# A change to a kernel

A Trainium2 kernel in Tile. Each change is traced through the code before it is run; then its result is given, and at the end why.

## The inputs

The reference program's inputs, by name, type and shape:

~~~text
L0_attn_u: float32 [4, 1024, 128]
L0_attn_A_log: float32 [128, 16]
L0_attn_W_x: float32 [96, 128]
L0_attn_W_dt: float32 [128, 64]
L0_attn_b_dt: float32 [128]
L0_attn_D_param: float32 [128]
L0_ffn_w_router: float32 [8, 128]
L0_ffn_w_up: float32 [8, 512, 128]
L0_ffn_b_up: float32 [8, 512]
L0_ffn_w_down: float32 [8, 128, 512]
L0_ffn_b_down: float32 [8, 128]
L1_attn_w_lin: float32 [496, 128]
L1_ffn_Wqkv: float32 [6, 128, 3072]
L1_ffn_q_scale: float32 [6, 64]
L1_ffn_k_scale: float32 [6, 64]
L1_ffn_Wo: float32 [6, 1024, 128]
L1_ffn_ln_g: float32 [6, 128]
L1_ffn_ln_b: float32 [6, 128]
L1_ffn_W1: float32 [6, 128, 682]
L1_ffn_b1: float32 [6, 682]
L1_ffn_W2: float32 [6, 341, 128]
L1_ffn_b2: float32 [6, 128]
~~~

## The kernel

This version passes the check below. Parts that the changes do not touch are left out, as marked.

~~~python
from contextlib import ExitStack
import numpy as np
import concourse.bass as bass
import concourse.tile as tile
from concourse import mybir
from concourse.masks import make_identity
from concourse._compat import with_exitstack
F32 = mybir.dt.float32
BF16 = mybir.dt.bfloat16
I32 = mybir.dt.int32
AF = mybir.ActivationFunctionType
ALU = mybir.AluOpType
AX = mybir.AxisListType
PSUM = bass.MemoryType.PSUM
P = 128
NB, SEQ, D = 4, 1024, 128
TPB = SEQ // P
BLK = 512
BPB = SEQ // BLK
STATE, RANK = 16, 64
NEXP, UP = 8, 512
SUB = 256
MAXT = 2 * TPB + NEXP - 1
NUC = UP // P
CH, CK, CR = 16, 31, 8
PADL = CK - 1
DEPTH, HEADS, DH, WIN = 6, 16, 64, 32
PRE = 3 * WIN
COLS = PRE + SEQ + 2 * WIN + 2
NBLK = NB * BPB
INNER = HEADS * DH
# ... lines 32 to 45 left out
class Late:
    space = PSUM
    def __init__(self, bank, make=lambda ap: ap):
        self.bank, self.make = bank, make
    def then(self, f):
        return Late(self.bank, lambda ap: f(self.make(ap)))
    def __getitem__(self, key):
        return self.then(lambda ap: ap[key])
    def rearrange(self, *a, **k):
        return self.then(lambda ap: ap.rearrange(*a, **k))
    def to_broadcast(self, shape):
        return self.then(lambda ap: ap.to_broadcast(shape))
    def model(self):
        return self.make(self.bank.like)
    @property
    def shape(self):
        return self.model().shape
# ... lines 63 to 81 stand in the diff
        n *= k
    return n
def extent(ap, flat):
# ... lines 85 to 91 left out
    for st, n in dims[1:]:
        if st:
            part, have = bits, 1
            while have < n:
                more = min(have, n - have)
# ... lines 97 to 103 left out
        out |= bits << (st * k)
    return out
class Order:
# ... lines 107 to 120 stand in the diff
        out = kw.get("out", args[0] if args else None)
        ins = [a for a in list(args) + list(kw.values()) if a is not out]
        ins = [a.ap if isinstance(a, bass.IndirectOffsetOnAxis) else a for a in ins]
        ins = [a for a in ins if isinstance(a, (Late, bass.AP))]
        if op == "matmul" and kw.get("start") is False:
            ins = ins + [out]
# ... lines 127 to 132 stand in the diff
        u.calls.append((op, args, kw))
        first = len(u.calls) == 1
        if self.forced is None:
# ... lines 136 to 138 left out
        elif first:
            u.cost, u.lag = self.forced, self.LAG[engine]
        func = next((a for a in args if isinstance(a, AF)), None)
        if func is not None:
            u.table = self.TABLE.get(str(func).split(".")[-1])
        if engine == "vector":
            u.both = not any(self.in_psum(a) for a in ins + [out]) and (
                len([a for a in ins if free_size(a) > 1]) > 1
            )
        for a in ins:
# ... lines 149 to 155 stand in the diff
    def touch(self, u, a, write):
        if isinstance(a, Late):
            b = a.bank
            if not b.writes:
                u.banks.append(b)
# ... lines 161 to 188 left out
        if v is not u and v.index not in u.before:
            u.before[v.index] = v
            v.after.append((u, read))
    def length(self, engine, op, out, ins, kw):
# ... lines 193 to 210 left out
        if op == "indirect_dma_start":
            side = kw["out"] if kw["out_offset"] is None else kw["in_"]
# ... lines 213 to 215 left out
        wide = [v for v in views if any(st == 0 for st, _ in list(v.ap)[1:])]
        return 0.18 + n * (1.7e-3 if wide or op == "tensor_scalar" else 2.12e-3), 0.08
    def arrange(self):
        units = self.units
        for u in units:
            u.left = len(u.before)
# ... lines 222 to 236 stand in the diff
                for u in line:
                    if u.index >= oldest + self.AHEAD:
                        continue
# ... lines 240 to 246 stand in the diff
                        t = max(t, clock["gpsimd"])
                    elif e == "gpsimd":
                        t = max(t, locked)
                    if u.table and u.table != table:
                        t += 1.28
                    found.append((t, u))
                if not found:
                    continue
                limit = min(t for t, _ in found) + self.NEAR[e]
                t, u = min((f for f in found if f[0] <= limit), key=lambda f: f[1].index)
# ... lines 257 to 263 stand in the diff
            if u.table:
                table = u.table
            clock[e] = t + u.cost
            if u.both:
                locked = clock[e]
            u.end = clock[e] + u.lag
            if e == "sync":
# ... lines 271 to 276 stand in the diff
            result.append((t, u))
# ... lines 278 to 283 stand in the diff
                if v.engine != e:
                    v.ready = max(v.ready, (u.end if read else clock[e]) + 0.08)
                elif read and e != "tensor":
                    v.ready = max(v.ready, u.end + 0.03)
                v.left -= 1
                if not v.left:
                    ready[v.engine].append(v)
        self.units = [u for _, u in result]
        self.times = [t for t, _ in result]
        return max(u.end for u in self.units)
# ... lines 294 to 301 left out
class Taker:
    def __init__(self, order, engine):
        self.order, self.engine = order, engine
    def __getattr__(self, op):
        return lambda *args, **kw: self.order.take(self.engine, op, args, kw)
class Together:
    def __init__(self, order, cost):
        self.order, self.cost = order, cost
# ... lines 310 to 315 stand in the diff
        self.order.open = self.order.forced = None
class Rings:
    def __init__(self, ctx, tc):
        self.pool = ctx.enter_context(tc.tile_pool(name="sb", bufs=1))
        self.held, self.turn = {}, {}
    def tile(self, shape, dt, name, tag=None, bufs=1):
        tag = tag or name
        n = int(np.prod(shape[1:]))
        ring = self.held.setdefault(tag, [])
        if len(ring) < bufs:
            ring.append(self.pool.tile([P, n], dt, tag=f"{tag}_{len(ring)}", name=f"{tag}_{len(ring)}"))
        k = self.turn[tag] = self.turn.get(tag, -1) + 1
        flat = ring[k % len(ring)][: shape[0], :n]
        if len(shape) == 2:
            return flat
        names = "abcd"[: len(shape) - 1]
        sizes = dict(zip(names[1:], shape[2:]))
        return flat.rearrange(f"p ({' '.join(names)}) -> p {' '.join(names)}", **sizes)
@with_exitstack
# ... lines 335 to 345 stand in the diff
        c.nc.give()
MAMBA, CONV = 60.0, 59.0
ALL, CHOSEN = 66.0, 145.0
def merge(jobs):
    done = [0.0] * len(jobs)
    live = list(range(len(jobs)))
    while live:
        k = min(live, key=lambda k: done[k] / jobs[k][1])
        cost = next(jobs[k][0], None)
        if cost is None:
            live.remove(k)
        else:
            done[k] += cost
class Common:
    def __init__(self, ctx, tc, io, out):
        self.io = io
        psum = ctx.enter_context(tc.tile_pool(name="q", bufs=1, space=PSUM))
        banks = [psum.tile([P, 512], F32, name=f"bank{k}") for k in range(7)]
        self.nc = nc = Order(tc.nc, banks)
        self.dma = dma = nc.sync.dma_start
        self.uin = io["u"].rearrange("b (t p) d -> p b t d", p=P)
        self.uout = out.rearrange("b (t p) d -> p b t d", p=P)
        self.sb = const = Rings(ctx, tc)
        dram = ctx.enter_context(tc.tile_pool(name="dram", bufs=1, space=bass.MemoryType.DRAM))
        self.dram = dram
        self.kept = [dram.tile([P, 4, D], F32, name=f"kept{k}") for k in range(NBLK)]
        self.rows = [dram.tile([PADL + SEQ, D], F32, name=f"rows{b}") for b in range(NB)]
# ... lines 373 to 379 left out
        self.x, self.hs = {}, {}
# ... lines 381 to 386 left out
        self.a_neg = const.tile([P, STATE], F32, name="a_neg")
        dma(out=self.wx, in_=io["W_xT"][:, :RANK])
# ... lines 389 to 424 left out
        for rows in self.rows:
# ... lines 426 to 430 left out
        for listed in self.listed:
            dma(
                out=listed.rearrange("(i p) d -> p i d", p=P),
                in_=zero[:, None, :].to_broadcast([P, MAXT, D]),
            )
    def load(self, k):
        b, j = divmod(k, BPB)
# ... lines 438 to 444 stand in the diff
    def inverse_root(self, dst, v, y):
        nc = self.nc
        e = self.sb.tile(list(v.shape), F32, "ne", tag=f"ne{v.shape[1]}", bufs=4)
        nc.vector.tensor_scalar(y.bitcast(I32), v.bitcast(I32), -0.5, MAGIC, ALU.mult, ALU.add)
        for k in range(3):
            nc.vector.tensor_tensor(out=e, in0=y, in1=v, op=ALU.mult)
            nc.vector.scalar_tensor_tensor(e, e, -0.5, y, ALU.mult, ALU.mult)
            nc.vector.scalar_tensor_tensor(dst if k == 2 else y, e, 1.5, y, ALU.add, ALU.mult)
    def layernorm(self, dst, src, n):
        nc = self.nc
        sb = self.sb
        st = sb.tile([P, n, 6], F32, "st", bufs=5)
        mean = sb.tile([P, n], F32, "mean", bufs=6)
        rs = sb.tile([P, n], F32, "rs", bufs=6)
        w = self.tiny()
        mv = w[:, : 2 * n].rearrange("p (g k) -> p g k", k=2)
        for g in range(n):
            nc.vector.bn_stats(out=st[:, g, :], in_=src[:, g, :])
            nc.vector.bn_aggr(out=mv[:, g, :], in_=st[:, g, :])
# ... lines 464 to 480 stand in the diff
                    dst[:, g, :],
                    src[:, g, :],
                    AF.Identity,
                    bias=mean[:, g : g + 1],
                    scale=rs[:, g : g + 1],
                )
    def transpose4(self, name, pieces):
        ps = self.bank(name)
        v = ps.rearrange("p (g f) -> p g f", g=4)
        with self.nc.together(0.11 * len(pieces)):
            for g, piece in enumerate(pieces):
                p, m = piece.shape
                self.nc.tensor.transpose(v[:m, g, :p], piece, self.ident[:p, :p])
        return v
    def norm(self, x, name, tag):
        xn = self.sb.tile([P, 4, D], F32, f"{name}_xn", tag=tag)
        self.layernorm(xn, x, 4)
        return xn
    def turned(self, xn, name):
# ... lines 500 to 520 stand in the diff
        pr = self.bank("pr")
        nc.tensor.matmul(pr[:RANK, :], self.wx, uT, start=True, stop=True)
        nc.scalar.copy(dtr, pr[:RANK, :])
        pb = self.bank("pb")
        nc.tensor.matmul(
            pb, self.wbc.rearrange("p k n -> p (k n)"), uT, start=True, stop=True
# ... lines 527 to 536 left out
        nc.scalar.activation(ex, pz, AF.Abs, bias=self.bdt)
        nc.scalar.activation(ex, ex, AF.Exp, scale=-1.0)
# ... lines 539 to 544 left out
        nc.gpsimd.tensor_tensor(out=dt, in0=dt, in1=y, op=ALU.add)
        nc.gpsimd.tensor_tensor(out=dtu, in0=dt, in1=uT, op=ALU.mult)
        yield 6
        def spread(n, name):
            ps = self.bank(name)
            nc.tensor.matmul(
                ps, self.sel[:, n : n + 1].to_broadcast([P, P]), parts, start=True, stop=True
# ... lines 552 to 566 stand in the diff
            nc.vector.tensor_tensor(
                out=hc, in0=spread(STATE + n, "csel"), in1=h, op=ALU.mult
            )
            if n:
                nc.gpsimd.tensor_tensor(out=y, in0=y, in1=hc, op=ALU.add)
            yield 2.5
# ... lines 573 to 579 stand in the diff
    def route(self, ks):
        nc = self.nc
        n = 4 * len(ks)
        full, row = [P, n, NEXP], [P, n]
        def tile(name, shape):
            flat = self.sb.tile([P, 8 * int(np.prod(shape[1:])) // n], F32, name, tag="e" + name)
            flat = flat[:, : int(np.prod(shape[1:]))]
            if len(shape) == 2:
                return flat
            return flat.rearrange("p (a b) -> p a b", b=shape[2])
        xn = self.sb.tile([P, 8, D], F32, "exn")
        lg = tile("lg", full)
        for i, k in enumerate(ks):
            part = xn[:, 4 * i : 4 * i + 4, :]
            self.layernorm(part, self.x[k], 4)
            yield 4
            xT = self.sb.tile([P, BLK], F32, "eT")
# ... lines 597 to 630 left out
        for i, dst in enumerate((gates, lg)):
# ... lines 632 to 637 left out
    def biases(self, i, gT, gates):
        nc = self.nc
        ps = self.transpose4("gTp", [gates[:, 4 * i + g, :] for g in range(4)])
# ... lines 641 to 643 left out
        with nc.together(0.9):
            for g in range(4):
                nc.tensor.matmul(
                    pa[:, g, :], gT[:NEXP, g * P : (g + 1) * P], self.bdn, start=True, stop=True
                )
        self.biased = pa
    def all_experts(self, k):
# ... lines 651 to 660 stand in the diff
        def up(sub, w):
            hg = []
            for i in range(NUC // 2):
                pu = self.bank("pu").rearrange("p (u f) -> p u f", u=2)
                h = self.sb.tile([P, 2, SUB], F32, "ehg", bufs=4)
                with nc.together(0.88):
# ... lines 667 to 680 left out
        def down(e, sub, w, hg):
            ts = slice(2 * sub, 2 * sub + 2)
            pd = self.bank("pdn")[:, : 2 * D].rearrange("p (g f) -> p g f", g=2)
            with nc.together(1.85):
                for g in range(2):
                    for uc in range(NUC):
                        nc.tensor.matmul(
                            pd[:, g, :],
                            hg[uc // 2][:, uc % 2, g * P : (g + 1) * P],
                            w[:, UP + uc * D : UP + (uc + 1) * D],
# ... lines 691 to 697 stand in the diff
            nc.gpsimd.tensor_tensor(out=acc[:, ts, :], in0=acc[:, ts, :], in1=ye, op=ALU.add)
            yield 1.5
        last = None
        for i in range(2 * NEXP):
            e, sub = divmod(i, 2)
            if sub == 0:
                w = ahead.pop(0)
            for cost, hg in up(sub, w):
                yield cost
            if i == 0:
                yield from self.biases(0, xn[:, :4, :].rearrange("p g f -> p (g f)"), gates)
                nc.scalar.copy(acc, self.biased)
# ... lines 710 to 717 stand in the diff
        self.layernorm(yn, acc, 4)
        nc.gpsimd.tensor_tensor(out=x, in0=x, in1=yn, op=ALU.add)
        yield 4
    def chosen_experts(self, ks):
        nc, dma = self.nc, self.dma
        n = 4 * len(ks)
        nt = 2 * n + NEXP - 1
# ... lines 725 to 727 left out
        def tile(name, shape, dt=F32):
            return self.sb.tile(shape, dt, name, tag="e" + name)
        def at(idx):
            return bass.IndirectOffsetOnAxis(ap=idx, axis=0)
        yield from self.route(ks)
        xn, _, lg, hot, gates, wgt = self.routed
# ... lines 734 to 738 left out
        with nc.together(1.2):
# ... lines 740 to 751 left out
            for t in range(n):
                nc.tensor.matmul(
                    count[:, w : w + NEXP],
                    self.ones,
                    flat[:, t * NEXP : (t + 1) * NEXP],
                    start=t == 0,
                    stop=t == n - 1,
# ... lines 759 to 765 stand in the diff
            in0=count[:, w : w + NEXP][:, :, None].to_broadcast(square),
            in1=self.steps[:, None, :NEXP].to_broadcast(square),
            op=ALU.is_gt,
        )
        nc.vector.tensor_reduce(out=tiles, in_=more, op=ALU.add, axis=AX.X)
        nc.vector.tensor_tensor_scan(ends, self.one8, tiles, 0.0, ALU.mult, ALU.add)
        nc.vector.tensor_tensor(out=starts, in0=ends, in1=tiles, op=ALU.subtract)
        nc.vector.scalar_tensor_tensor(
            lg, starts[:, None, :].to_broadcast(full), float(P), before, ALU.mult, ALU.add
        )
        places = tile("places", [P, 2, n])
        idx = tile("idx", [P, 2, n], I32)
        for i in range(2):
# ... lines 779 to 786 stand in the diff
            in0=self.steps[:, NEXP : NEXP + nt][:, :, None].to_broadcast(wide),
            in1=ends[:, None, : NEXP - 1].to_broadcast(wide),
            op=ALU.is_ge,
        )
        nc.vector.tensor_reduce(out=whose, in_=past, op=ALU.add, axis=AX.X)
        nc.vector.tensor_scalar(
            widx, whose, float(P), self.steps[:, NEXP + MAXT :], ALU.mult, ALU.add
        )
        yield 3
        for t in range(n):
            for i in range(2):
                nc.gpsimd.indirect_dma_start(
                    out=listed[:, :],
                    out_offset=at(idx[:, i, t : t + 1]),
                    in_=xn[:, t, :],
                    in_offset=None,
# ... lines 803 to 809 stand in the diff
            xs = self.sb.tile([P, D], F32, "exs", bufs=2)
            dma(out=xs, in_=listed[i * P : (i + 1) * P, :])
            return w, xs
        def down(i, w, hg):
            pd = self.bank("pdn")[:, :D]
            with nc.together(0.92):
                for u in range(NUC):
                    nc.tensor.matmul(
                        pd,
                        hg[:, u, :],
                        w[:, UP + u * D : UP + (u + 1) * D],
# ... lines 821 to 830 stand in the diff
            px = self.bank("pxs")[:, :P]
            nc.tensor.transpose(px, xs, self.ident)
            xT = self.sb.tile([P, P], F32, "exsT", bufs=2)
            nc.scalar.copy(xT, px)
            yield 1
            pu = self.bank("pu").rearrange("p (u f) -> p u f", u=NUC)
            with nc.together(0.92):
# ... lines 838 to 841 left out
            hg = self.sb.tile([P, NUC, P], F32, "ehg", bufs=4)
            for u in range(NUC):
                nc.scalar.activation(
                    hg[:, u, :], pu[:, u, :], AF.Gelu, bias=w[:, 2 * UP + u : 2 * UP + u + 1]
                )
            yield 2
# ... lines 848 to 855 stand in the diff
        for i, k in enumerate(ks):
            yield from self.biases(i, self.sb.tile([P, BLK], F32, "eT"), gates)
            acc = self.biased
# ... lines 859 to 865 stand in the diff
                    nc.vector.scalar_tensor_tensor(
                        acc[:, g, :], yk, wgt[:, j, t : t + 1], acc[:, g, :], ALU.mult, ALU.add
                    )
            yn = xn[:, :4, :]
            self.layernorm(yn, acc, 4)
            nc.gpsimd.tensor_tensor(out=self.x[k], in0=self.x[k], in1=yn, op=ALU.add)
            yield 5
    def conv(self, k):
        nc, dma = self.nc, self.dma
# ... lines 875 to 880 stand in the diff
        dma(out=rows[r0 : r0 + BLK, :].rearrange("(g p) d -> p g d", p=P), in_=xn)
        yield 4
        xT = self.sb.tile([P, BLK], F32, "cxT")
# ... lines 884 to 894 stand in the diff
                    in_=bass.AP(first.tensor, first.offset, [[D, P], [1, (k1 - k0) * D]]),
                )
                near.append(piece)
            pw = self.bank("pw")
            nc.tensor.matmul(
                pw[:, : CH * CK], xT[:, g * P : (g + 1) * P], self.wl, start=True, stop=True
# ... lines 901 to 930 left out
            for k0, k1 in ((0, 8), (8, CK - half)):
                nc.gpsimd.tensor_tensor(
# ... lines 933 to 935 left out
                    op=ALU.add,
                )
            nc.vector.tensor_reduce(
# ... lines 939 to 961 stand in the diff
        (slice(0, half), h[:half, PRE + c0 : PRE + c0 + n]),
        (slice(half, P), h[half:, PRE + c0 + 1 : PRE + c0 + 1 + n]),
    ]
class Transformer:
    def __init__(self, ctx, c):
        self.c, self.nc, self.io = c, c.nc, c.io
        one = self.sb = c.sb
        self.mask = one.tile([P, 2, 64], BF16, name="mask")
        self.identb = one.tile([P, P], BF16, name="identb")
        self.lng = one.tile([P, DEPTH], F32, name="lng")
        self.lnb = one.tile([P, DEPTH], F32, name="lnb")
        self.b1 = one.tile([P, 2, 3, DEPTH], F32, name="b1")
        self.b2 = one.tile([P, DEPTH], F32, name="b2")
        self.maskf = one.tile([P, 2, 64], F32, name="maskf", tag="exsT", bufs=2)
        self.wvod = [c.dram.tile([P, 2, 8, D], F32, name=f"wvod{l}") for l in range(DEPTH)]
        self.rotd = [c.dram.tile([P, TPB, 4, DH], F32, name=f"rotd{l}") for l in range(DEPTH)]
        self.w, self.rot = {}, {}
    def prepare(self):
        nc, dma, io, c = self.nc, self.c.dma, self.io, self.c
# ... lines 981 to 985 left out
        ):
            dma(out=t, in_=io[k])
        nc.gpsimd.tensor_copy(self.mask, self.maskf)
        nc.gpsimd.tensor_copy(self.identb, c.ident)
        for g in range(2):
# ... lines 991 to 1037 stand in the diff
            w = self.sb.tile([P, INNER], F32, f"wqk{s}")
            self.c.dma(out=w, in_=self.io["Wqkv"][l, :, s * INNER : (s + 1) * INNER])
            self.w["qk", s] = w
    def load_rot(self, i, l, t):
        rot = self.sb.tile([P, 4, DH], F32, "rot", bufs=3)
        self.c.dma(out=rot, in_=self.rotd[l][:, t])
        self.rot[i] = rot
    def load_vo(self, l):
        w = self.sb.tile([P, 2, INNER // P, D], F32, "wvo")
        self.c.dma(out=w, in_=self.wvod[l])
        self.w["vo"] = w
    def load_ffn(self, l):
        dma, io = self.c.dma, self.io
        w1 = self.sb.tile([P, 2 * DI], F32, "w1")
        w2 = self.sb.tile([P, 3, D], F32, "w2")
        dma(out=w1, in_=io["W1"][l])
        dma(out=w2[:, :2, :], in_=io["W2"][l, : 2 * P].rearrange("(k p) d -> p k d", p=P))
        dma(out=w2[: DI - 2 * P, 2, :], in_=io["W2"][l, 2 * P :])
        self.w["ffn"] = w1, w2
    def project(self, i, b, t):
        nc, c = self.nc, self.c
        lhs = c.hs[b][0][:, PRE + t * P : PRE + (t + 1) * P]
        full, half = [P, HEADS, DH], [P, HEADS // 2, DH]
        rs = []
        rot = self.rot.pop(i)
        w = c.tiny()
        ss = w[:, :32]
        for s in range(2):
            r = self.sb.tile(full, F32, "r", tag=f"r{s}", bufs=2)
            rb = self.sb.tile(full, F32, "rb", bufs=2)
            for j in range(2):
                hd = slice(8 * j, 8 * j + 8)
                ps = c.bank("qk")
                nc.tensor.matmul(
# ... lines 1072 to 1078 stand in the diff
                    out=r[:, hd, :], in0=pv, in1=cos.to_broadcast(half), op=ALU.mult
                )
                nc.vector.tensor_tensor(
                    out=rb[:, hd, :].rearrange("p h (k d) -> p h k d", k=2),
                    in0=swapped(ps),
                    in1=sin.rearrange("p (k d) -> p k d", k=2)[:, None].to_broadcast(
# ... lines 1085 to 1110 left out
    def turn(self, rs, kT):
# ... lines 1112 to 1122 left out
    def scores(self, t, qT, kT):
# ... lines 1124 to 1126 left out
        with nc.together(2.0):
# ... lines 1128 to 1131 left out
            for a in range(8):
                for g in range(4):
                    for e in range(2):
                        rows = slice(e * 64, (e + 1) * 64)
# ... lines 1136 to 1145 left out
        at = self.sb.tile([P, 8, 2, 2 * WIN], F32, "at", bufs=2)
# ... lines 1147 to 1162 left out
        return at
    def windows(self, b, t, chunks):
        nc, c = self.nc, self.c
        px = c.bank("px").rearrange("p (g f) -> p g f", f=P)
        with nc.together(0.11 * len(chunks)):
# ... lines 1168 to 1182 stand in the diff
            with nc.together(0.45):
                for a in range(4):
                    nc.tensor.transpose(
                        pt[:, a, :], at[:, 4 * j + a].rearrange("p e k -> p (e k)"), c.ident
                    )
            nc.scalar.copy(aT[:, 4 * j : 4 * j + 4, :], pt)
        yield xw
        zT = self.sb.tile([P, 2, 4, 8, WIN], F32, "zT")
        for j in range(2):
            pz = [c.bank("z").rearrange("p (g a q) -> p g a q", g=2, a=8) for e in range(2)]
            with nc.together(0.97):
                for i in range(2):
                    g = 2 * j + i
                    for e in range(2):
                        rows = slice(e * 64, (e + 1) * 64)
# ... lines 1198 to 1210 left out
        py = c.bank("py")
# ... lines 1212 to 1222 left out
        for (rows, src), (_, dst) in zip(halves(h0, t * P, P), halves(h1, t * P, P)):
# ... lines 1224 to 1230 left out
        ps = c.transpose4("fT", [h1[:, c0 + g * P : c0 + (g + 1) * P] for g in range(4)])
        xn = self.sb.tile([P, 4, D], F32, "fxn")
# ... lines 1233 to 1258 left out
        py = c.bank("fy")
        for k, (u0, m) in enumerate(DI_CHUNKS):
            nc.tensor.matmul(py, w2[:m, k, :], prods[k][:m], start=k == 0, stop=k == 2)
        for (rows, src), (_, dst) in zip(halves(h1, j * BLK, BLK), halves(h0, j * BLK, BLK)):
# ... lines 1263 to 1265 left out
    def output(self, b, j):
        nc, c = self.nc, self.c
        h0 = c.hs[b][0]
        half = P // 2
        ps = [c.bank("t_b")[:, : 4 * half].rearrange("p (g f) -> p g f", g=4) for e in range(2)]
# ... lines 1271 to 1274 left out
        yn = self.sb.tile([P, 4, D], F32, "t_yn", tag="fxn")
# ... lines 1276 to 1279 left out
        c.dma(out=xs, in_=c.kept[b * BPB + j])
        nc.gpsimd.tensor_tensor(out=yn, in0=yn, in1=xs, op=ALU.add)
        c.dma(out=c.uout[:, b, 4 * j : 4 * j + 4, :], in_=yn)
    def run(self):
        c = self.c
        tiles = [(b, l, t) for b in range(NB) for l in range(DEPTH) for t in range(TPB)]
        per = DEPTH * TPB
        projected = {}
        def table(i):
# ... lines 1289 to 1291 left out
        def ahead(i):
            table(i + 1)
            if i < len(tiles):
                b, l, t = tiles[i]
                if i == 0:
                    self.load_qk(0)
                projected[i] = self.project(i, b, t)
# ... lines 1299 to 1313 stand in the diff
        self.load_vo(0)
        self.load_ffn(0)
        kT = self.keys(None)
        at = xw = None
        coming = going = None
        for i in range(len(tiles) + 4):
# ... lines 1320 to 1325 left out
            if 0 < i <= len(tiles):
                bm, lm, tm = tiles[i - 1]
                mixing = self.mix(bm, tm, at, xw if tm else None)
                xw = next(mixing)
# ... lines 1330 to 1333 left out
            if i < len(tiles):
                at = self.scores(t, qT, kT)
# ... lines 1336 to 1363 left out
class Line:
    def __init__(self, jobs, share):
        self.jobs, self.share = list(jobs), share
        self.steps, self.done = None, 0.0
    def time(self, t):
        whole = int(t)
        k = whole % 4
        upto = sum(self.share[:k]) + self.share[k] * (t - whole)
        return (whole - k) + upto * 4 / sum(self.share)
    def advance(self, i, part):
        while self.jobs:
            (stage, total), k, first, last = self.jobs[0]
            now = i + part
            if now <= first:
                return
            if self.steps is None:
                self.steps, self.done = stage(k), 0.0
            a, z = self.time(first), self.time(last)
            due = total * (self.time(now) - a) / (z - a)
            while now >= last or self.done < due:
                cost = next(self.steps, None)
                if cost is None:
                    self.jobs.pop(0)
                    self.steps = None
                    break
                self.done += cost
            else:
                return
def rotary():
    f = np.float32
    half = np.arange(0, DH, 2, dtype=f)
# ... lines 1395 to 1400 left out
    rows = []
# ... lines 1402 to 1410 left out
    first = ok & ((np.arange(P)[:, None] >= WIN) | (j >= WIN))
    return np.where(np.stack([first, ok], 1), np.float32(0.0), np.float32(-BIG)).astype(np.float32)
def steps():
    rows = np.concatenate([np.arange(NEXP) * P, np.arange(MAXT)])
    rows = np.broadcast_to(rows, (P, NEXP + MAXT))
# ... lines 1416 to 1461 left out
    given = layouts({k: np.asarray(v) for k, v in inputs.items()})
    arrays = {f"in_{k}": a for k, a in given.items()}
    io = {
        k: nc.dram_tensor(f"in_{k}", a.shape, mybir.dt.from_np(a.dtype), kind="ExternalInput").ap()
        for k, a in given.items()
    }
# ... lines 1468 to 1472 left out
~~~

## The check

Each version is built for the chip and then run in the instruction-level simulator with its race detector on. The run must end, and the outputs must be finite and agree with the reference within bounds. A version can fail by a data race, a semaphore race, a deadlock, NaN or inf, wrong values, a read of memory that it has not written, or a refusal by the build. The simulator fills memory that was never written with NaN and refuses most reads of bytes that still belong to an earlier tile. Tile gives a tile its slot at its first write; tiles of one tag take their slots in the order in which the code first writes them, while other ready work may be reordered; a deadlock over slots is found when the kernel is built.

## Change 1, to the kernel above

~~~diff
--- before.py
+++ after.py
@@ -63,19 +63,20 @@
     def real(self):
         return self.make(self.bank.ap)
 class Bank:
-    def __init__(self, like):
+    def __init__(self, like, name):
+        self.name = name
         self.like, self.ap, self.left, self.writes, self.reads = like, None, 0, [], []
 class Unit:
     __slots__ = (
         "engine", "calls", "cost", "lag", "before", "after", "banks", "uses", "left", "ready",
-        "end", "index", "table", "both", "given",
+        "end", "index", "table", "both", "given", "side",
     )
     def __init__(self, engine, index):
         self.engine, self.index = engine, index
         self.calls, self.cost, self.lag = [], 0.0, 0.0
         self.before, self.after, self.banks, self.uses = {}, [], [], []
         self.left, self.ready, self.end = 0, 0.0, 0.0
-        self.table, self.both, self.given = None, False, False
+        self.table, self.both, self.given, self.side = None, False, False, False
 def free_size(ap):
     n = 1
     for _, k in list(ap.ap)[1:]:
@@ -107,14 +108,15 @@
     AHEAD = 500
     LAG = {"tensor": 0.20, "vector": 0.10, "scalar": 0.12, "gpsimd": 0.08, "sync": 0.0}
     NEAR = {"tensor": 0.05, "vector": 0.05, "scalar": 0.25, "gpsimd": 0.40, "sync": 1.0}
+    MOST = {"qk": 3}
     TABLE = {"Exp": "exp", "Gelu": "gelu", "Ln": "ln"}
     def __init__(self, nc, banks):
         self.nc, self.free = nc, [(0.0, k) for k in range(len(banks))]
         self.psum, self.units, self.seen, self.open = banks, [], {}, None
         for name in self.LAG:
             setattr(self, name, Taker(self, name))
-    def bank(self):
-        return Late(Bank(self.psum[0]))
+    def bank(self, name):
+        return Late(Bank(self.psum[0], name))
     def together(self, cost):
         return Together(self, cost)
     def take(self, engine, op, args, kw):
@@ -127,6 +129,7 @@
         u = self.open
         if u is None or u.engine != engine:
             u = Unit(engine, len(self.units))
+            u.side = self.side
             self.units.append(u)
             if self.open is not None:
                 raise ValueError("another engine in a unit")
@@ -149,7 +152,7 @@
             self.touch(u, a, False)
         self.touch(u, out, True)
         return u
-    forced = None
+    forced, side = None, False
     @staticmethod
     def in_psum(a):
         return isinstance(a, Late) or a.space == PSUM
@@ -222,15 +225,20 @@
         clock = {e: 0.0 for e in self.LAG}
         ready = {e: [u for u in units if u.engine == e and not u.left] for e in self.LAG}
         pipe, table, locked = 0.0, None, 0.0
-        oldest, needy, k_needy = 0, [u for u in units if u.banks], 0
+        oldest, needy = 0, [[u for u in units if u.banks and u.side == k] for k in (False, True)]
+        for line in needy:
+            line.reverse()
         free = list(self.free)
+        held, stuck = {}, False
         result = []
         while len(result) < len(units):
-            while units[oldest].given:
+            while oldest + 1 < len(units) and (units[oldest].given or units[oldest].side):
                 oldest += 1
-            while k_needy < len(needy) and needy[k_needy].given:
-                k_needy += 1
-            eldest = needy[k_needy] if k_needy < len(needy) else None
+            for line in needy:
+                while line and line[-1].given:
+                    line.pop()
+            eldest = [line[-1] for line in needy if line]
+            first = min(eldest, key=lambda u: u.index, default=None)
             best = None
             for e, line in ready.items():
                 found = []
@@ -240,7 +248,10 @@
                     t = max(clock[e], u.ready)
                     if u.banks:
                         n = len(u.banks)
-                        if len(free) < n or (u is not eldest and len(free) < n + 2):
+                        if len(free) < n + (0 if u is first or stuck else 1 if u in eldest else 2):
+                            continue
+                        name = u.banks[0].name
+                        if held.get(name, 0) >= self.MOST.get(name, 9):
                             continue
                         t = max(t, free[n - 1][0])
                     if u.both:
@@ -257,7 +268,11 @@
                 if best is None or t < best[0]:
                     best = t, u
             if best is None:
-                raise ValueError("no unit can be given out")
+                if stuck:
+                    raise ValueError("no unit can be given out")
+                stuck = True
+                continue
+            stuck = False
             t, u = best
             e = u.engine
             ready[e].remove(u)
@@ -271,6 +286,7 @@
                 pipe = max(pipe, t) + (u.lag - 2.0)
                 u.end = pipe + 2.0
             for b in u.banks:
+                held[b.name] = held.get(b.name, 0) + 1
                 b.ap = self.psum[free.pop(0)[1]]
                 b.slot = next(k for k, p in enumerate(self.psum) if p is b.ap)
             u.given = True
@@ -278,6 +294,7 @@
             for b in u.uses:
                 b.left -= 1
                 if not b.left:
+                    held[b.name] -= 1
                     free.append((u.end + 0.08, b.slot))
                     free.sort()
             for v, read in u.after:
@@ -310,6 +327,7 @@
     def __enter__(self):
         o = self.order
         o.open = Unit("tensor", len(o.units))
+        o.open.side = o.side
         o.units.append(o.open)
         o.forced = self.cost
     def __exit__(self, *_):
@@ -335,11 +353,9 @@
 def sandwich(ctx: ExitStack, tc: tile.TileContext, io: dict, out: bass.AP):
     c = Common(ctx, tc, io, out)
     t = Transformer(ctx, c)
-    prepare = t.prepare()
-    for _ in c.mamba(0):
-        next(prepare, None)
-    merge([(c.mamba(1), MAMBA), (c.all_experts(0), ALL), (prepare, 2.0 * DEPTH)])
-    merge([(c.conv(0), CONV), (c.all_experts(1), ALL)])
+    merge([(c.mamba(0), MAMBA), (t.prepare(), 4.0)])
+    merge([(c.mamba(1), MAMBA), (c.all_experts(0), ALL)])
+    merge([(c.conv(0), CONV), (c.all_experts(1), ALL), (c.mamba(2), MAMBA)])
     t.run()
     c.nc.arrange()
     with tc.manual_schedule():
@@ -438,7 +454,7 @@
         self.x[k] = self.sb.tile([P, 4, D], F32, "x", bufs=4)
         self.dma(out=self.x[k], in_=self.uin[:, b, 4 * j : 4 * j + 4, :])
     def bank(self, name):
-        return self.nc.bank()
+        return self.nc.bank(name)
     def tiny(self):
         self.word += 1
         return self.words[:, self.word % 8, :]
@@ -464,17 +480,8 @@
         nc.vector.tensor_scalar(rs, mv[:, :, 1], EPS, None, ALU.add)
         self.inverse_root(rs, rs, w[:, 32 : 32 + n])
         if src.space == PSUM:
-            nc.vector.tensor_copy(mean, mv[:, :, 0])
-            for g in range(n):
-                nc.vector.tensor_scalar(
-                    dst[:, g, :],
-                    src[:, g, :],
-                    mean[:, g : g + 1],
-                    rs[:, g : g + 1],
-                    ALU.subtract,
-                    ALU.mult,
-                )
-        else:
+            pass
+        if True:
             nc.vector.scalar_tensor_tensor(mean, mv[:, :, 0], -1.0, rs, ALU.mult, ALU.mult)
             for g in range(n):
                 nc.scalar.activation(
@@ -500,21 +507,26 @@
         ps = self.transpose4(f"{name}_T", [xn[:, g, :] for g in range(4)])
         return ps.rearrange("p g f -> p (g f)")
     def big(self):
-        return self.sb.tile([P, 4 * BLK], F32, "near", bufs=3)
+        return self.sb.tile([P, 4 * BLK], F32, "near", bufs=2)
     def mamba(self, k):
         nc = self.nc
         j = k % BPB
         if k not in self.x:
             self.load(k)
         x = self.x[k]
-        big = [self.big() for _ in range(3)]
-        uT, dt, y, dtu = [big[0][:, i * BLK : (i + 1) * BLK] for i in range(4)]
-        ex, w, spare = [big[1][:, i * BLK : (i + 1) * BLK] for i in range(3)]
-        parts = big[1][:, 3 * BLK :].bitcast(BF16)[:, :BLK]
-        abs_, hs = [[big[2][:, (2 * i + e) * BLK : (2 * i + e + 1) * BLK] for e in range(2)] for i in range(2)]
-        hcs = [spare, self.sb.tile([P, BLK], F32, "cxT")]
+        if k == 1:
+            pairs = [self.sb.tile([P, 2, BLK], F32, f"r{i % 2}", bufs=2) for i in range(4)]
+            pieces = [pair[:, e, :] for pair in pairs for e in range(2)]
+            parts = self.sb.tile([P, 2, BLK], F32, "at", bufs=2)[:, 0, :]
+        else:
+            pieces = [self.sb.tile([P, BLK], F32, f"m{i}") for i in range(8)]
+            parts = self.sb.tile([P, BLK // 2], F32, "m8")
+        uT, dt, y, dtu, ex, w = pieces[:6]
+        hcs, states = pieces[4:6], pieces[6:8]
+        parts = parts.bitcast(BF16)[:, :BLK]
         dtr = y[:RANK]
-        xn = self.norm(x, "m", "cxn")
+        xn = y.rearrange("p (g d) -> p g d", g=4)
+        self.layernorm(xn, x, 4)
         yield 4
         nc.scalar.copy(uT, self.turned(xn, "m"))
         yield 2
@@ -552,15 +564,14 @@
             )
             return ps
         for n in range(STATE):
-            ab = abs_[n % 2]
-            nc.scalar.activation(ab, dt, AF.Exp, scale=self.a_neg[:, n : n + 1])
-            h = hs[n % 2]
+            h = states[n % 2]
+            nc.scalar.activation(h, dt, AF.Exp, scale=self.a_neg[:, n : n + 1])
             hc = hcs[n % 2] if n else y
             db = spread(n, "db")
             nc.vector.tensor_tensor(out=db, in0=db, in1=dtu, op=ALU.mult)
             state = self.carry[n % 2][:, n : n + 1]
             nc.vector.tensor_tensor_scan(
-                h, ab, db, state if j else 0.0, ALU.mult, ALU.add
+                h, h, db, state if j else 0.0, ALU.mult, ALU.add
             )
             if j < BPB - 1:
                 nc.scalar.copy(state, h[:, BLK - 1 :])
@@ -573,7 +584,7 @@
         nc.vector.scalar_tensor_tensor(y, uT, self.dpar, y, ALU.mult, ALU.add)
         yield 2
         ps = self.transpose4("m_b", [y[:, g * P : (g + 1) * P] for g in range(4)])
-        yn = self.sb.tile([P, 4, D], F32, "m_yn", tag="cxn")
+        yn = uT.rearrange("p (g d) -> p g d", g=4)
         self.layernorm(yn, ps, 4)
         nc.gpsimd.tensor_tensor(out=x, in0=x, in1=yn, op=ALU.add)
         yield 4
@@ -651,10 +662,10 @@
         nc, dma = self.nc, self.dma
         x = self.x[k]
         def weights(e):
-            w = self.sb.tile([P, 2 * UP + NUC], F32, "ewt", bufs=3)
+            w = self.sb.tile([P, 2 * UP + NUC], F32, "ewt", bufs=2)
             dma(out=w, in_=self.io["w_ex"][e * P : (e + 1) * P, :])
             return w
-        ahead = [weights(0), weights(1)]
+        ahead = [weights(0)]
         yield from self.route([k])
         xn, xT, _, _, gates, _ = self.routed
         acc = xn[:, 4:8, :]
@@ -691,7 +702,7 @@
                             start=uc == 0,
                             stop=uc == NUC - 1,
                         )
-            ye = self.sb.tile([P, 2, D], F32, "ey", bufs=3)
+            ye = self.sb.tile([P, 2, D], F32, "ey", bufs=2)
             nc.vector.tensor_tensor(
                 out=ye, in0=pd, in1=gates[:, ts, e : e + 1].to_broadcast([P, 2, D]), op=ALU.mult
             )
@@ -710,8 +721,8 @@
                 yield 2
             if last:
                 yield from down(*last)
-            if sub == 0 and e + 2 < NEXP:
-                ahead.append(weights(e + 2))
+            if sub == 0 and e + 1 < NEXP:
+                ahead.append(weights(e + 1))
             last = e, sub, w, hg
         yield from down(*last)
         yn = xn[:, :4, :]
@@ -759,7 +770,11 @@
                 )
         before = count[:, :w].rearrange("p (t e) -> p t e", e=NEXP)
         square = [P, NEXP, NEXP]
-        more, tiles = tile("more", square), tile("tiles", [P, NEXP])
+        wide = [P, nt, NEXP - 1]
+        past = tile("past", wide)
+        more = past.rearrange("p t e -> p (t e)")[:, : NEXP * NEXP]
+        more = more.rearrange("p (e m) -> p e m", e=NEXP)
+        tiles = tile("tiles", [P, NEXP])
         ends, starts = tile("ends", [P, NEXP]), tile("starts", [P, NEXP])
         nc.vector.tensor_tensor(
             out=more,
@@ -779,8 +794,7 @@
             nc.vector.tensor_tensor(out=hot[i], in0=hot[i], in1=lg, op=ALU.mult)
             nc.vector.tensor_reduce(out=places[:, i, :], in_=hot[i], op=ALU.add, axis=AX.X)
         nc.vector.tensor_copy(idx, places)
-        wide = [P, nt, NEXP - 1]
-        past, whose = tile("past", wide), tile("whose", [P, nt])
+        whose = tile("whose", [P, nt])
         widx = tile("widx", [P, nt], I32)
         nc.vector.tensor_tensor(
             out=past,
@@ -803,7 +817,7 @@
                 )
                 yield 1
         def fetch(i):
-            w = self.sb.tile([P, 2 * UP + NUC], F32, "ewt", bufs=3)
+            w = self.sb.tile([P, 2 * UP + NUC], F32, "ewt", bufs=2)
             nc.gpsimd.indirect_dma_start(
                 out=w, out_offset=None, in_=self.io["w_ex"], in_offset=at(widx[:, i : i + 1])
             )
@@ -821,10 +835,10 @@
                         start=u == 0,
                         stop=u == NUC - 1,
                     )
-            ye = self.sb.tile([P, 2, D], F32, "ey", bufs=3)[:, 0, :]
+            ye = self.sb.tile([P, 2, D], F32, "ey", bufs=2)[:, 0, :]
             nc.scalar.copy(ye, pd)
             dma(out=results[i * P : (i + 1) * P, :], in_=ye)
-        ahead = [fetch(0), fetch(1)]
+        ahead = [fetch(0)]
         last = None
         for i in range(nt):
             w, xs = ahead.pop(0)
@@ -848,8 +862,8 @@
             if last:
                 down(*last)
             last = i, w, hg
-            if i + 2 < nt:
-                ahead.append(fetch(i + 2))
+            if i + 1 < nt:
+                ahead.append(fetch(i + 1))
             yield 1
         down(*last)
         yield 1
@@ -859,7 +873,7 @@
             for g in range(4):
                 t = 4 * i + g
                 for j in range(2):
-                    yk = self.sb.tile([P, 2, D], F32, "ey", bufs=3)[:, 0, :]
+                    yk = self.sb.tile([P, 2, D], F32, "ey", bufs=2)[:, 0, :]
                     nc.gpsimd.indirect_dma_start(
                         out=yk, out_offset=None, in_=results[:, :], in_offset=at(idx[:, j, t : t + 1])
                     )
@@ -875,6 +889,7 @@
         b, j = divmod(k, BPB)
         x, rows = self.x.pop(k), self.rows[b]
         half = (CK + 1) // 2
+        size = 1 if b == 0 else 4
         xn = self.norm(x, "c", "cxn")
         yield 4
         r0 = PADL + j * BLK
@@ -884,11 +899,14 @@
         nc.scalar.copy(xT, self.turned(xn, "c"))
         yield 2
         y = self.sb.tile([P, 4, D], F32, "cy", tag="cxn")
+        turn = 0
         for g in range(4):
             t0 = j * BLK + g * P
             near = []
             for k0, k1 in ((0, half), (half, CK)):
-                piece = self.big().rearrange("p (k h r) -> p k h r", h=CH, r=CR)
+                piece = self.sb.tile([P, 4 * BLK], F32, "zT") if k == 0 and turn % 3 == 2 else self.big()
+                turn += 1
+                piece = piece.rearrange("p (k h r) -> p k h r", h=CH, r=CR)
                 first = rows[t0 + k0 : t0 + k0 + 1, :]
                 dma(
                     out=piece[:, : k1 - k0].rearrange("p k h r -> p (k h r)"),
@@ -939,23 +957,29 @@
                 out=y[:, g, :], in_=flat[0].rearrange("p k f -> p f k"), op=ALU.add, axis=AX.X
             )
             yield 1.25
-        self.layernorm(y, y, 4)
+            if g % size == size - 1:
+                self.finish(k, x, y, slice(g + 1 - size, g + 1))
+                yield 10 * size / 4
+    def finish(self, k, x, y, ts):
+        nc = self.nc
+        b, j = divmod(k, BPB)
+        n = ts.stop - ts.start
+        x, y = x[:, ts, :], y[:, ts, :]
+        self.layernorm(y, y, n)
         nc.gpsimd.tensor_tensor(out=x, in0=x, in1=y, op=ALU.add)
-        yield 4
-        dma(out=self.kept[k], in_=x)
-        if j == 0:
+        self.dma(out=self.kept[k][:, ts, :], in_=x)
+        if b not in self.hs:
             self.hs[b] = [
                 self.sb.tile([P, COLS], F32, f"hs{i}", bufs=2 - i) for i in range(2)
             ]
             for h in self.hs[b][: 2 if b == 0 else 1]:
                 nc.gpsimd.memset(h[:, : PRE + 1], 0.0)
                 nc.gpsimd.memset(h[:, PRE + SEQ :], 0.0)
-        tn = self.norm(x, "t", "cxn")
-        yield 4
-        ps = self.turned(tn, "t")
-        for part, dst in halves(self.hs[b][0], j * BLK, BLK):
-            nc.scalar.copy(dst, ps[part])
-        yield 2
+        self.layernorm(y, x, n)
+        ps = self.transpose4("t_T", [y[:, g, :] for g in range(n)])
+        ps = ps.rearrange("p g f -> p (g f)")
+        for part, dst in halves(self.hs[b][0], j * BLK + ts.start * P, n * P):
+            nc.scalar.copy(dst, ps[part][:, : n * P])
 def halves(h, c0, n):
     half = P // 2
     return [
@@ -991,47 +1015,48 @@
             for k, (c0, m) in enumerate(DI_CHUNKS):
                 dma(out=self.b1[:m, g, k, :], in_=io["b1T"][g * DI + c0 : g * DI + c0 + m, :])
         yield 0
-        for l in range(DEPTH):
-            wvwo = self.sb.tile([P, 2, INNER // P, D], F32, "zT")
-            wv, wo = wvwo[:, 0], wvwo[:, 1]
-            wvo = self.sb.tile([P, 2, INNER // P, D], F32, "wvo")
-            dma(out=wv, in_=io["WvT"][l])
-            dma(out=wo, in_=io["Wo"][l].rearrange("(k p) d -> p k d", p=P))
-            for j in range(2):
-                pair = [c.bank("vo") for e in range(2)]
-                with nc.together(1.0):
-                    for a in range(4):
-                        for e in range(2):
-                            rows = slice(e * 64, (e + 1) * 64)
-                            nc.tensor.matmul(
-                                pair[e][:, a * P : (a + 1) * P],
-                                wv[rows, 4 * j + a, :],
-                                wo[rows, 4 * j + a, :],
-                                start=True,
-                                stop=True,
-                            )
-                for e in range(2):
-                    nc.scalar.copy(
-                        wvo[:, e, 4 * j : 4 * j + 4, :].rearrange("p a d -> p (a d)"), pair[e]
-                    )
-            dma(out=self.wvod[l], in_=wvo)
+        yield from self.prepare_layer(0)
+    def prepare_layer(self, l):
+        nc, dma, io, c = self.nc, self.c.dma, self.io, self.c
+        for j in range(2):
+            both = self.sb.tile([P, 8, D], F32, "exn")
+            wv, wo = both[:, :4], both[:, 4:]
+            dma(out=wv, in_=io["WvT"][l][:, 4 * j : 4 * j + 4])
+            dma(
+                out=wo,
+                in_=io["Wo"][l, 4 * j * P : 4 * (j + 1) * P].rearrange("(k p) d -> p k d", p=P),
+            )
+            pair = [c.bank("vo") for e in range(2)]
+            with nc.together(1.0):
+                for a in range(4):
+                    for e in range(2):
+                        rows = slice(e * 64, (e + 1) * 64)
+                        nc.tensor.matmul(
+                            pair[e][:, a * P : (a + 1) * P],
+                            wv[rows, a, :],
+                            wo[rows, a, :],
+                            start=True,
+                            stop=True,
+                        )
+            for e in range(2):
+                wvo = self.sb.tile([P, BLK], F32, "eT")
+                nc.scalar.copy(wvo, pair[e])
+                dma(
+                    out=self.wvod[l][:, e, 4 * j : 4 * j + 4, :].rearrange("p a d -> p (a d)"),
+                    in_=wvo,
+                )
             yield 1
-            scl = self.sb.tile([P, 4, DH], F32, "rot", bufs=3)
-            dma(
-                out=scl.rearrange("p s d -> p (s d)"),
-                in_=io["qk_scale"][l].rearrange("s d -> (s d)").partition_broadcast(P),
-            )
-            for h in range(2):
-                ts = slice(4 * h, 4 * h + 4)
-                rot = self.sb.tile([P, 4, 4 * DH], F32, "rb", bufs=2)
-                dma(out=rot, in_=io["rot"][:, ts].rearrange("p t s d -> p t (s d)"))
-                nc.gpsimd.tensor_tensor(
-                    out=rot,
-                    in0=rot,
-                    in1=scl.rearrange("p s d -> p (s d)")[:, None, :].to_broadcast([P, 4, 4 * DH]),
-                    op=ALU.mult,
-                )
-                dma(out=self.rotd[l][:, ts].rearrange("p t s d -> p t (s d)"), in_=rot)
+        for h in range(2):
+            scl = self.sb.tile([P, 2, D], F32, "ey", bufs=2).rearrange("p a b -> p (a b)")
+            dma(out=scl, in_=io["qk_scale"][l].rearrange("s d -> (s d)").partition_broadcast(P))
+            ts = slice(4 * h, 4 * h + 4)
+            rot = self.sb.tile([P, 8, D], F32, "exn").rearrange("p t d -> p (t d)")
+            rot = rot.rearrange("p (t k) -> p t k", t=4)
+            dma(out=rot, in_=io["rot"][:, ts].rearrange("p t s d -> p t (s d)"))
+            nc.gpsimd.tensor_tensor(
+                out=rot, in0=rot, in1=scl[:, None, :].to_broadcast([P, 4, 4 * DH]), op=ALU.mult
+            )
+            dma(out=self.rotd[l][:, ts].rearrange("p t s d -> p t (s d)"), in_=rot)
             yield 1
     def load_qk(self, l):
         for s in range(2):
@@ -1072,7 +1097,7 @@
                     ps, lhs, self.w["qk", s][:, j * 512 : (j + 1) * 512], start=True, stop=True
                 )
                 pv = ps.rearrange("p (h d) -> p h d", d=DH)
-                sq = self.sb.tile(half, F32, "sq", bufs=3)
+                sq = self.sb.tile(half, F32, "sq", bufs=2)
                 nc.scalar.activation(sq, pv, AF.Square)
                 cos, sin = rot[:, 2 * s, None, :], rot[:, 2 * s + 1]
                 nc.vector.tensor_tensor(
@@ -1168,15 +1193,15 @@
             for i, g in enumerate(chunks):
                 c0 = PRE + t * P + (g - 1) * WIN
                 nc.tensor.transpose(px[:, i, :], c.hs[b][0][:, c0 : c0 + P], c.ident)
-        xw = self.sb.tile([P, 4, P], F32, "xw", bufs=3)
+        xw = self.sb.tile([P, 4, P], F32, "xw", bufs=2)
         n = len(chunks)
         nc.scalar.copy(xw[:, 4 - n :, :], px[:, :n, :])
         return xw
     def mix(self, b, t, at, before):
         nc, c = self.nc, self.c
-        xw = self.windows(b, t, range(4))
         if before is None:
             before = self.windows(b, t, (-2, -1))
+        xw = self.windows(b, t, range(4))
         aT = self.sb.tile([P, 8, P], F32, "aT", bufs=2)
         for j in range(2):
             pt = c.bank("aTp").rearrange("p (a f) -> p a f", f=P)
@@ -1299,15 +1324,17 @@
                 if t == TPB - 1 and i + 1 < len(tiles):
                     self.load_qk((l + 1) % DEPTH)
         M, E, C = (c.mamba, MAMBA), (c.chosen_experts, CHOSEN), (c.conv, CONV)
-        experts = [(E, (2, 3), 18, 30), (E, (4, 5), 56, 78), (E, (6, 7), 84, 118)]
-        others = [(C, 1, 0, 2.6), (M, 2, 2.6, 11), (M, 3, 11, 18), (M, 4, 18, 30)]
-        others += [(C, 2, 30, 38), (C, 3, 38, 46), (M, 5, 46, 56), (M, 6, 56, 67)]
-        others += [(M, 7, 67, 78), (C, 4, 78, 87), (C, 5, 87, 97), (C, 6, 118, 130)]
-        others += [(C, 7, 130, 144)]
-        lines = [Line(experts, [1.45, 1.0, 0.05, 1.5]), Line(others, [1.1, 1.0, 0.8, 1.1])]
+        experts = [(E, (2, 3), 8, 26), (E, (4, 5), 52, 70), (E, (6, 7), 98, 118)]
+        mambas = [(M, 3, 0, 8), (M, 4, 10, 32), (M, 5, 32, 52), (M, 6, 52, 74), (M, 7, 74, 98)]
+        convs = [(C, 1, 0, 2.6), (C, 2, 26, 35), (C, 3, 35, 44), (C, 4, 70, 80), (C, 5, 80, 90), (C, 6, 118, 127), (C, 7, 127, 138)]
+        layers = [((self.prepare_layer, 4.0), l, 1.6 * l - 1.6, 1.6 * l) for l in range(1, DEPTH)]
+        lines = [Line(experts, [1.45, 1.0, 0.05, 1.5])]
+        lines += [Line(jobs, [1.1, 1.0, 0.8, 1.1]) for jobs in (convs, mambas, layers)]
         def along(i, part):
+            c.nc.side = True
             for line in lines:
                 line.advance(i, part)
+            c.nc.side = False
         table(0)
         ahead(0)
         ahead(1)
~~~

### Trace

1. The hunks in order.
- Bank, Unit, Order: a bank name, a `side` flag, `MOST = {"qk": 3}`, two `needy` lines, `held`, `stuck`, and an `oldest` that skips side units. These touch the issue order and the choice among 7 PSUM banks.
- `sandwich`: `mamba(2)` joins the third merge; `prepare` covers layer 0 only.
- `layernorm`: PSUM sources take the ScalarE path.
- `near` goes from 3 to 2 slots. `mamba` takes `m0`..`m8`, or `r0`, `r1`, `at` for k == 1. The scan runs in place, `xn` aliases `y`, `yn` aliases `uT`.
- `ewt` and `ey` go from 3 to 2 slots; prefetch depth is 1.
- `more` aliases `past`.
- `conv` uses `zT` every third piece for k == 0; `finish` is new.
- `prepare_layer` uses `exn`, `eT`, `ey`.
- `sq` and `xw` go from 3 to 2; the `windows` calls swap.
- `run` has new job times and four lines.

2. What orders accesses? `Rings` allocates each slot once as a pool tile with its own tag. `take` records reads and writes through `touch`, whose body is left out. A reuse is therefore ordered by recording order. The danger is a slot handed to a second user while the first still has reads to record.

3. Ring sizes. A slot is made by `pool.tile([P, n])` at its first request and sliced with `[:n]`.
- `r0`, `r1` in `mamba(1)`: n = 2·512 = 1024; `project` asks 16·64 = 1024.
- `at`: 1024 against 8·2·64 = 1024.
- `zT`: 2048 against 2·4·8·32 = 2048.
- `exn` 1024, `eT` 512, `ey` 256 in every user.
- `wvo` is first made by `load_vo`, 2048.
- `epast`: `more` needs 64 elements; n = 8 gives nt = 23 and 23·7 = 161.
All sizes agree.

4. Space. Added: `m0`..`m7` 16384 B, `m8` 1024 B and, from `layernorm` with n = 1, `ne1` in four slots 16 B, 17424 B in all. Freed: `near` 8192, `ewt` 4112, `xw` 2048, `sq` 2048, `ey` 1024, `emore` 256, 17680 B in all. The printed net, before padding, is −256 B. The total cannot be formed.

5. Do two `mamba` share pieces? `mamba(0)` ends in merge 1, and `mamba(2)` uses `m*` in merge 3. Blocks 3 to 7 sit in one `Line`, which pops a job only when its generator ends. `mamba(1)` takes pairs r0_0, r1_0, r0_1, r1_1, four distinct slots, before `project` is recorded. No overlap.

6. Aliases inside `mamba`.
- `xn` in `y` is read by the transposes into `uT`; then `dtr = y[:RANK]` is written.
- `hcs` are `ex` and `w`. Their printed uses precede `yield 6`; lines 527 to 544 are partly left out.
- n = 0: `h` receives exp, the scan writes `h` from `h` and `db`, `hc = y` is written after `dt = dt + y`. n = 15 uses `states[1]`, `hcs[1]`.
- The scan has output identical to its first input, one PSUM input and one SBUF input. Each element is read before its own result is written. The Trainium skill does not say whether the builder accepts this form.
- `yn` in `uT` is written after `scalar_tensor_tensor(y, uT, self.dpar, y, ...)`, the last read.

7. `layernorm` from PSUM. `mean` becomes −mean·rs and the activation gives src·rs + mean, the same value. The Trainium skill, "PSUM — Partial Sum Buffer", lets ScalarE read PSUM and warns that two engines on one bank collide. The activation for g waits on `rs`, which follows all `bn_stats` of the bank through `bn_aggr`. That data chain separates them.

8. `ewt` with 2 slots. `all_experts`: weights(0) takes slot A. At i = 0 weights(1) takes B. At i = 2, `w` is B, `down(*last)` reads A for (0, 1), and then weights(2) takes A. At i = 14, e + 1 = 8 fetches nothing. `chosen_experts`: at trip i, `down(i-1)` is recorded before `fetch(i+1)` reuses its slot. `ey` is written and read with no `yield` between in each printed use.

9. Does `prepare_layer` clash with the experts over `exn` (one slot)? In merge 1 no expert runs. Layers 1 to 5 run in time 0 to 8, and the last job has `last` = 8.0. `E (2,3)` returns while `now <= first`, so it starts only after 8. The experts line advances before the layers line, so layer 5 must be closed by a call at `now` = 8.0 exactly, such as `along(8, 0)` or `along(7, 1)`. The `along` calls are left out. If the calls skip 8.0, the final step may remain. Layer 5 spans 6.4 to 8 with cost 4: steps start when `due` exceeds 0, 1, 2, 3, so the fourth step is recorded once three quarters of the warped span has passed. What remains then is the empty `next`. A clash needs no call in about 7.65 to 8.0.

10. Same boundary for `x[3]`: `M 3` has `last` = 8 and `E (2,3)` reads `x[3]`. `route` handles block 2 first, with yields, and `due` is small just after 8. The mambas line drains in that same call because `now >= last`. The passing table has the same shared boundaries, and the drain rule closes this one.

11. The `x` ring, 4 slots, loads in order 0 to 7. x4 at 10 reuses x0, finished in merge 3. x5 at 32 reuses x1, finished at 2.6. x6 at 52 reuses x2, finished at 35. x7 at 74 reuses x3, finished at 44. Experts follow their mambas (52, 98) and convs follow their experts (26, 70, 118), the experts line first in each call.

12. Are the tables ready? `rotd[1]` is loaded by `table(i + 1)` about three tiles ahead, near i = 5; layer 1 is done at 1.6. Layer 5 is first needed near 37.

13. `hs`. `ahead(0)` and `ahead(1)` read block 0 tiles, written in merge 3. Conv 1 writes tiles 4 to 7 one at a time by 2.6, a time unchanged from before. `hs0` has 2 slots: batch 1 is made by 35, batch 2 by 80 in slot 0 after batch 0 ends near 50, batch 3 by 127 after batch 1 ends near 98. Conv 3 ends at 44, before the projection of tile 48.

14. `conv` pieces for k == 0: g0 near0, near1; g1 zT, near0; g2 near1, zT; g3 near0, near1. Each pair is distinct and `zT` has no other user in merge 3. In `finish`, n = 1: `y` is read by the add, then rewritten by `layernorm(y, x, n)`; only `ps[part][:, : n * P]` is read, which the transposes wrote. `y` shares the one `cxn` slot with `xn`, whose reads precede; `mamba` has left that tag.

15. `xw` with 2 slots. t = 0: `before` takes A, `xw` B. t = 1: `xw` takes A, `before` is B. t = 2: the new `xw` takes B, last read by the z matmuls of mix 1. These must be recorded before the next `next(mixing)`; lines 1330 to 1363 are left out, though a mix resumes within its own trip by the shape of the loop.

16. `arrange`. `together` units can take two banks and `stuck` removes the reserve when nothing is ready. If more than 7 banks, or more than 3 `qk`, had to be held, it raises. `qk` readers depend on older units only, and `oldest` stays at the earliest open main unit, so older units pass the `AHEAD` test. A hoarding stall remains possible but is not shown.

17. No printed line gives a certain fault. The riskiest new access is the `exn` hand-over at time 8, closed by `if now <= first: return` together with the `due` pacing. The in-place scan and a raise in `arrange` come next. The forecast is a pass.

Verdict before the run: it passes the check (chance of passing: 66 in 100).

### Result

The version passed the check. It also gave the right result on a Trainium2 chip.

## Why change 1 passed

A near version produced NaN or inf:

~~~text
NonfiniteError: dt.float32@r0_1_155_set+512:[[1024, 128], [1, 512]]_acted has 32896 nonfinite elements, 50.1953125%
~~~

From that version to this one:

~~~diff
--- before.py
+++ after.py
@@ -516,9 +516,6 @@
         x = self.x[k]
         if k == 1:
-            pieces = [
-                self.sb.tile([P, 2, BLK], F32, f"r{i % 2}", bufs=2)[:, e, :]
-                for i in range(4)
-                for e in range(2)
-            ]
+            pairs = [self.sb.tile([P, 2, BLK], F32, f"r{i % 2}", bufs=2) for i in range(4)]
+            pieces = [pair[:, e, :] for pair in pairs for e in range(2)]
             parts = self.sb.tile([P, 2, BLK], F32, "at", bufs=2)[:, 0, :]
         else:
@@ -1203,7 +1200,7 @@
     def mix(self, b, t, at, before):
         nc, c = self.nc, self.c
-        xw = self.windows(b, t, range(4))
         if before is None:
             before = self.windows(b, t, (-2, -1))
+        xw = self.windows(b, t, range(4))
         aT = self.sb.tile([P, 8, P], F32, "aT", bufs=2)
         for j in range(2):
~~~

The riskiest place is the borrowing of `r0` and `r1` in `mamba(1)`, which needs eight disjoint 512-wide pieces. The deciding rule comes from the code: `Rings.tile` advances `turn` on every call and returns `ring[k % len(ring)]`. The line `pairs = [self.sb.tile([P, 2, BLK], F32, f"r{i % 2}", bufs=2) for i in range(4)]` makes four calls, giving r0_0, r1_0, r0_1, r1_1, and both halves of each are used.

The near version called `tile` once per `(i, e)`, four times per two-slot tag. Half 0 always came from slot 0 and half 1 from slot 1, so eight names covered four regions: `uT` with `ex`, `dt` with `w`, `y` with `states[0]`, `dtu` with `states[1]`.

The message names `r0_1` at +512, 128 by 512, with 32896 of 65536 elements nonfinite. That region is the one shared by `dt` and `w`, which is also `hcs[1]`. The instruction is not named. Likely it is an activation on overwritten data: either `activation(h, dt, AF.Exp, ...)` after the n = 1 write of `hc` replaced `dt`, or one in the left-out lines. The aliasing is in the addresses, so a chip would likely be wrong too (not run). The second hunk of that diff removes a separate fault that the message does not name: with two `xw` slots and the old call order, the `xw` of t = 1 took the slot still in use as `before`.

The trace in hindsight. The forecast was right. Step 5 decided it: "r0_0, r1_0, r0_1, r1_1, four distinct slots" follows `Rings.tile` correctly. Step 15 did the same for the swapped `windows` calls, the other hunk that separates the two versions. Step 17 ranked the `exn` hand-over as riskiest and did not name the `pairs` line. Steps 2, 6, 9, 10, 12, 15 and 16 rested on left-out lines: the body of `touch`, the uses of `ex` and `w`, the spacing of the `along` calls, `table`, the resumption of `mix`, and the bank demand. The result settles that the in-place scan builds and gives right values on the chip, that `arrange` does not raise, that space suffices, and that the hand-overs at time 8 hold.

To carry over. When several buffers are cut from a ring allocator that advances on every call, run the calls by hand and list slot and offset for each name, checking that names live together are disjoint.
